# A change to a kernel

A Trainium2 kernel in raw Bass. Each change is traced through the code before it is run; then its result is given, and at the end why.

## The inputs

From the reference program:

~~~python
kernel_name = 'mk_recurrent_d2_jaxref_r8_4292d5'
~~~

The reference program's inputs, by name, type and shape:

~~~text
L0_attn_q: float32 [8, 512, 128]
L0_attn_W_query: float32 [16, 128, 8]
L0_attn_W_key: float32 [16, 128, 8]
L0_attn_W_val: float32 [16, 128, 8]
L0_attn_W_out: float32 [16, 8, 128]
L0_ffn_norm_w: float32 [128]
L0_ffn_w_macro: float32 [4, 128]
L0_ffn_w_micro: float32 [4, 2, 128]
L0_ffn_w1: float32 [8, 256, 128]
L0_ffn_w2: float32 [8, 128, 256]
L1_attn_random_phases: float32 [128]
L1_attn_W_mag: float32 [128, 128]
L1_attn_b_mag: float32 [128]
L1_attn_W_q: float32 [128, 128]
L1_attn_b_q: float32 [128]
L1_attn_ln_g: float32 [512]
L1_attn_ln_b: float32 [512]
L1_attn_W1: float32 [256, 512]
L1_attn_b1: float32 [256]
L1_attn_W2: float32 [128, 256]
L1_attn_b2: float32 [128]
L1_ffn_router_w: float32 [8, 128]
L1_ffn_w1: float32 [128, 1024]
L1_ffn_w2: float32 [1024, 128]
~~~

## The kernel

This version passes the check below. Parts that the changes do not touch are left out, as marked.

~~~python
from contextlib import ExitStack
import numpy as np
import concourse.bass as bass
from concourse import mybir
F32 = mybir.dt.float32
F32R = mybir.dt.float32r
BF16 = mybir.dt.bfloat16
ALU = mybir.AluOpType
ACT = mybir.ActivationFunctionType
AX = mybir.AxisListType
P = 128
B, S, D = 8, 512, 128
NT = S // P
H, HD = 16, 8
HJ = H // 2
PIECES = 3
Q_PART = (0, 0, 0, 1, 1, 2)
K_PART = (0, 1, 2, 0, 1, 0)
ROWS = len(Q_PART) * HD
STACK_Q = ((0, 0, 0, 3), (3 * HD, 1, 0, 2), (5 * HD, 2, 0, 1))
STACK_K = ((0, 0, 1, 3), (3 * HD, 0, 1, 2), (5 * HD, 0, 0, 1))
STACK_DMAS = 2 * (len(STACK_Q) + len(STACK_K)) + 2
E0, F0 = 8, 256
C0 = E0 * F0 // P
LOOPS = 2
GROUPS = 4
E1 = 8
G1 = 2 * D
CTX = 4
ROUND = float(1.5 * 2 ** 23)
TWO_PI_A = 6.28125
TWO_PI_B = float(2 * np.pi - 6.28125)
PI_BELOW = 3.1415925
MAG = 2.5
FIRST = dict(ident=128, wq=128, wk=128, wv=128, wr=GROUPS + E0, norm_w=1, phases=1, b_mag=1, b_q=1,
             ln_g=CTX, ln_b=CTX, lower=128, pos=S)
SECOND = dict(wo=128, w_mag=128, w_q=128, w2m=G1, wr1=E1, w1m=CTX * G1)
def columns(widths, name):
    at = 0
    for n, w in widths.items():
        if n == name:
            return slice(at, at + w)
        at += w
def build(nc, x, first, second, w1, w2, v1, v2, rows, out):
    ctx = ExitStack()
    with ctx:
        def sb(name, shape, dt=F32):
            return ctx.enter_context(nc.sbuf_tensor(name, shape, dt))
        def psum(name, shape, dt=F32):
            return ctx.enter_context(nc.psum_tensor(name, shape, dt))
        c_first = sb("c_first", [P, sum(FIRST.values())])
        c_second = sb("c_second", [P, sum(SECOND.values())])
        def f_(name):
            return c_first[:, columns(FIRST, name)]
        def g_(name):
            return c_second[:, columns(SECOND, name)]
# ... lines 57 to 61 left out
        w1_hi, w1_lo = sb("w1_hi", [P, C0 * P], F32R), sb("w1_lo", [P, C0 * P], F32R)
# ... lines 63 to 125 left out
        scr = [nc.dram_tensor(f"scr_{n}", [PIECES, 2, HD * HJ, S], BF16).ap() for n in "qk"]
        scr_m = nc.dram_tensor("scr_m", [2, PIECES * HJ, S], BF16).ap()
        zeros = nc.dram_tensor("zeros", [PIECES, HJ, S], BF16).ap()
        ps_s = psum("ps_s", [P, 4, S])
        ps_u = psum("ps_u", [P, 2, S])
        ps_y = psum("ps_y", [P, S])
        ps_m = psum("ps_m", [P, S])
        ps_u16 = ps_u[:, 0, :].bitcast(BF16)
        y_bank = (ps_y, ps_m)
        def y2_bank(ex):
            return (ps_y[:, :], ps_m[:, :], ps_u[:, 0, :], ps_u[:, 1, :])[ex % 4 if ex < 7 else 0]
        def u_bank(loop, c):
            if loop == 0 and c < HEAD_CHUNKS:
                return ps_s[:, c, :]
            ring = (ps_u[:, 0, :], ps_u[:, 1, :], ps_y[:, :])
            return ring[c % 3] if c < 12 else ring[c % 2]
        def last_bank(t):
            return ps_m if t < NT // 2 else ps_u[:, 1, :]
        def sem(name):
            return ctx.enter_context(nc.semaphore(name))
        first_in, second_in, v_in = sem("first_in"), sem("second_in"), sem("v_in")
        w_in = sem("w_in")
        x_in, stored, zeroed = sem("x_in"), sem("stored"), sem("zeroed")
# ... lines 149 to 154 left out
        for name in (
            "nstats_ok nrstd_ok nz_ok nssq_ok nzs_ok nzT_ps nT_ok qkv_ps part_ok rest_ok parts_ok v_ok "
            "scr_out stack_in x_used ssq_ok rstd_ok zs_ok z_ok zT_ps xT_ok hi_ok lo_ok lg_ps lg_ok lt_in lt_ok "
            "cw_ok u_ps h_ok y_ps yc_ok za_ok zc_ok s1_ps max_ok mp_ok mpt_ps mpt_ok m_out early_shift late_shift s2_ps p_ok "
            "pv_ps o_ok oN_ps on_ok onT_ps hT_ok att_ps gate_ok x1_ok stats_ok yn_ok ynb_ok mq_ps r_ok b_ok abs_ok head_T_ps head_xT_ok head_hi_ok head_lo_ok head_lg_ps head_u_ps tg_ok ph_ok "
            "sc_ok acc_ok inv_in mem_ok f_ps a_ok sg_in sg_ok c01_ok rot_in ri_ok sq_ok g_ps var_ok ga_ok "
            "ge_ok gT_ps gT_ok mlp_ps share_ok out_ok dve pool"
        ).split():
            body[name] = sem(name)
        numbers = sorted(int(s.num) for s in body.values())
        assert numbers[-1] - numbers[0] == len(numbers) - 1
        w = type("W", (), body)
        shifted = (w.early_shift, w.late_shift)
        ACT_SHARES = 3
        HEAD_CHUNKS = 2
        POOL_SQUARES = range(0, 6)
        UNITS = 2 * H
        ROUND_UNITS = UNITS // 2
        ORDER = [half * HJ + 2 * g + a for g in range(4) for half in range(2) for a in range(2)]
        after = {}
        for n in range(UNITS):
            r_ = n % ROUND_UNITS
            if n < ROUND_UNITS:
                at = (0, (2, 4, 6, 8)[r_] if r_ < 4 else 9 + r_)
            else:
                at = (1, (-1, -1, 3, 6, 8)[r_] if r_ < 5 else 7 + r_)
            after.setdefault(at, []).append(n)
        block = ctx.enter_context(nc.Block())
        @block.sync
        def _(e):
            def stack(in_body):
                for which in range(2):
                    e.wait_ge(w.parts_ok, which + 1)
# ... lines 188 to 192 left out
                for which in range(2):
                    for half in range(2):
                        dst = k_st if which else q_st[:, half]
                        for pattern in (STACK_K if which else STACK_Q):
                            row, first_part, step, n = pattern
# ... lines 198 to 207 left out
            def shift(r):
                e.wait_ge(w.mpt_ok, r + 1)
                e.dma_start(scr_m[r], mpt[:, :]).then_inc(w.m_out, 16)
                e.wait_ge(w.m_out, 16 * (r + 1))
                src = scr_m[r].rearrange("(p g h a) n -> p g h a n", g=2, h=2, a=2)
                for half in range(2):
                    at = 64 * half + ROWS
                    for g in range(2):
                        e.dma_start(q_st[at:at + PIECES, half, 4 * r + 2 * g:4 * r + 2 * g + 2, :], src[:, g, half]
                                    ).then_inc(shifted[r], 16)
            def gather():
                e.wait_ge(met, 4)
                e.nop().then_inc(met, -4)
                e.sem_clear(range(numbers[0], numbers[-1] + 1))
                for n in go:
                    e.sem_inc(go[n], 1)
# ... lines 224 to 233 left out
            e.dma_start(w2_sb[:, :, :], w2.rearrange("p (c d) -> p c d", c=C0)).then_inc(v_in, 16)
            e.dma_start(v2_sb[:, :, :], v2.rearrange("p (c d) -> p c d", c=E1)).then_inc(v_in, 16)
            e.wait_ge(w.stack_in, 16 * STACK_DMAS)
            e.sem_inc(stored, 16)
# ... lines 238 to 251 left out
        def meet(e, name):
            e.drain().then_inc(met, 1)
            e.wait_ge(go[name], 1)
            e.nop().then_inc(go[name], -1)
        @block.tensor
        def _(e):
            def transposed(src, dst, idt, done):
                for t in range(NT):
                    i = e.transpose(dst(t), src(t), idt)
                i.then_inc(done, 1)
            def next_T(in_body):
                e.wait_ge(w.nz_ok, 1)
                if in_body:
                    e.wait_ge(w.p_ok, 2 * 4 * NT)
                transposed(lambda t: z[:, t, :], lambda t: ps_s[:, 3, t * P:(t + 1) * P], ident, w.nzT_ps)
            def next_q():
                e.wait_ge(w.nT_ok, 1)
                e.matmul(ps_s[:, 0, :], wq, nT[:, :], start=True, stop=True).then_inc(w.qkv_ps, 1)
            def next_k():
                e.matmul(ps_s[:, 1, :], wk, nT[:, :], start=True, stop=True).then_inc(w.qkv_ps, 1)
            def next_v():
                for t in range(NT):
                    i = e.matmul(ps_s[:, 2, t * P:(t + 1) * P], nT[:, t * P:(t + 1) * P], wv, start=True, stop=True)
                i.then_inc(w.qkv_ps, 1)
            def unit(n):
                if n >= 2:
                    e.wait_ge(w.max_ok, n - 1)
                elif n:
                    e.wait_ge(w.lg_ok, 1)
                else:
                    e.wait_ge(w.h_ok, HEAD_CHUNKS)
                half, j = ORDER[n // 2] // HJ, ORDER[n // 2] % HJ
                for a in range(2):
                    t = 2 * (n % 2) + a
                    i = e.matmul(ps_s[:, t, :], q_st[:, half, j, t * P:(t + 1) * P], k_st[:, j, :],
                                 start=True, stop=True)
                i.then_inc(w.s1_ps, 1)
            def shift_rows(r):
                e.wait_ge(w.mp_ok, r + 1)
                e.wait_ge(w.h_ok, C0 * (r + 1))
                transposed(lambda t: mp[:, t, :], lambda t: ps_u16[0:PIECES * HJ, t * P:(t + 1) * P],
                           ident_b[:, :], w.mpt_ps)
            def logits(bank, done):
                for t in range(NT):
                    i = e.matmul(bank[:, t * 12:(t + 1) * 12], xT[:, t * P:(t + 1) * P], wr, start=True, stop=True)
                i.then_inc(done, 1)
            def first_chunk(u, c, low_ready, done):
                cols = slice(c * P, (c + 1) * P)
                e.matmul(u, w1_hi[:, cols], x_hi[:, :], start=True, stop=False)
                e.matmul(u, w1_lo[:, cols], x_hi[:, :], start=False, stop=False)
                if low_ready is not None:
                    e.wait_ge(low_ready, 1)
                e.matmul(u, w1_hi[:, cols], x_lo[:, :], start=False, stop=True).then_inc(done, 1)
            def head_T():
                e.wait_ge(w.nzs_ok, 1)
                transposed(lambda t: zs[:, t, :], lambda t: ps_s[:, 3, t * P:(t + 1) * P], ident, w.head_T_ps)
            def head_logits():
                e.wait_ge(w.head_xT_ok, 1)
                logits(ps_s[:, 2, :], w.head_lg_ps)
            def head_chunks():
                e.wait_ge(w.head_hi_ok, 1)
                for c in range(HEAD_CHUNKS):
                    first_chunk(u_bank(0, c), c, w.head_lo_ok if c == 0 else None, w.head_u_ps)
            def second_product(bank, n, ex, t, weights, per):
                for c in range(per):
                    m = per * ex + c
                    i = e.matmul(bank[:, t * P:(t + 1) * P], hid[:, m, t * P:(t + 1) * P], weights[:, m, :],
                                 start=c == 0, stop=c == per - 1)
                if t == NT - 1 or (n < LOOPS and ex == E0 - 1 and t == NT // 2 - 1):
                    i.then_inc(w.y_ps, 1)
            e.wait_ge(first_in, 16)
            next_T(False)
# ... lines 324 to 333 left out
            for c in range(CTX):
                e.matmul(ps_m[:, 0:G1], hid[:, 8, c * P:(c + 1) * P], w1m[:, c, :], start=c == 0, stop=False)
            e.matmul(ps_m[:, 0:G1], ones[0:1, :], rows_sb[:, 0:G1], start=False, stop=True)
            i = e.matmul(ps_m[:, G1:G1 + D], ones[0:1, :], rows_sb[:, G1:G1 + D], start=True, stop=True)
            i.then_inc(set_act, 1)
            e.wait_ge(v_in, 32)
            meet(e, "pe")
            with e.Fori(0, B):
                for loop in range(LOOPS):
                    if loop:
                        for m in after[(1, -1)]:
                            unit(m)
                        for t in range(NT):
                            e.wait_ge(w.zs_ok, t + 1)
                            i = e.transpose(ps_m[:, t * P:(t + 1) * P], zs[:, t, :], ident)
                        i.then_inc(w.zT_ps, 1)
                        e.wait_ge(w.xT_ok, 1)
                        logits(ps_m, w.lg_ps)
                        e.wait_ge(w.hi_ok, 1)
                        e.wait_ge(w.mpt_ok, 1)
                    for i_ in range(0 if loop else HEAD_CHUNKS, C0):
                        n = C0 * loop + i_
                        if i_ >= 3:
                            e.wait_ge(w.h_ok, n - 2 if i_ < 14 else n - 1)
                        first_chunk(u_bank(loop, i_), i_, w.lo_ok if n == C0 else None, w.u_ps)
                        for m in after.get((loop, i_), ()):
                            unit(m)
                    for ex in range(E0):
                        e.wait_ge(w.h_ok, C0 * loop + 2 * ex + 2)
                        if ex == 1 and loop:
                            e.wait_ge(w.lg_ok, 2)
                        if ex >= 2:
                            e.wait_ge(w.yc_ok, (E0 - 2) * loop + ex - 1)
                        if ex == E0 - 1:
                            shift_rows(loop)
                        for t in range(NT):
                            bank = last_bank(t) if ex == E0 - 1 else y_bank[ex % 2]
                            second_product(bank, loop, ex, t, w2_sb, 2)
                            if t % 2:
                                for m in after.get((loop, C0 + 2 * ex + t // 2), ()):
                                    unit(m)
                def heads(g):
                    return [(0, 2 * g), (0, 2 * g + 1), (1, 2 * g), (1, 2 * g + 1)]
                def scores(v, pair):
                    g, kt = v // NT, v % NT
                    if v == 0:
                        e.wait_ge(w.max_ok, UNITS - 1 + pair)
                        e.wait_ge(w.early_shift, 64)
                    else:
                        e.wait_ge(w.p_ok, 2 * (v - 1) + pair + 1)
                    if g == 2 and kt == 0:
                        e.wait_ge(w.late_shift, 64)
                    for a in range(2):
                        half, j = heads(g)[2 * pair + a]
                        i = e.matmul(ps_s[:, 2 * pair + a, :], k_st[:, j, kt * P:(kt + 1) * P], q_st[:, half, j, :],
                                     start=True, stop=True)
                    i.then_inc(w.s2_ps, 1)
                def values(v):
                    g, kt = v // NT, v % NT
                    e.wait_ge(w.p_ok, 2 * v + 2)
                    if kt == 0:
                        if g >= 2:
                            e.wait_ge(w.o_ok, g - 1)
                        elif g == 1:
                            e.wait_ge(w.z_ok, 2 * NT * LOOPS)
                        else:
                            e.wait_ge(w.mpt_ok, 2)
                    for a, (half, j) in enumerate(heads(g)):
                        i = e.matmul(ps_u[32 * a:32 * a + 32, g % 2, :], v_aug[:, kt * H + HJ * half + j, :],
                                     probs[:, v % 2, a, :], start=kt == 0, stop=kt == NT - 1,
                                     tile_position=(0, 32 * a))
                    i.then_inc(w.pv_ps, 1)
                def back(g):
                    e.wait_ge(w.o_ok, g + 1)
                    if g:
                        e.wait_ge(w.on_ok, g)
                    else:
                        e.wait_ge(w.z_ok, 2 * NT * LOOPS)
                    transposed(lambda t: o_sb[:, t * P:(t + 1) * P], lambda t: ps_m[:, t * P:(t + 1) * P],
                               ident, w.oN_ps)
                scores(0, 0)
                scores(0, 1)
                for v in range(4 * NT):
                    if v + 1 < 4 * NT:
                        scores(v + 1, 0)
                        scores(v + 1, 1)
                    values(v)
                    if v % NT == 1 and v > NT:
                        back(v // NT - 1)
                next_T(True)
                back(3)
                next_q()
                e.wait_ge(w.on_ok, 4)
                transposed(lambda t: on[:, t, :, :].rearrange("p g k -> p (g k)"),
                           lambda t: ps_m[:, t * P:(t + 1) * P], ident, w.onT_ps)
                e.wait_ge(w.hT_ok, 1)
                for t in range(NT):
                    i = e.matmul(ps_y[:, t * P:(t + 1) * P], hT[:, t * P:(t + 1) * P], wo, start=True, stop=True)
                i.then_inc(w.att_ps, 1)
                next_k()
                next_v()
                for t in range(NT):
                    e.wait_ge(w.yn_ok, t + 1)
                    i = e.transpose(ps_m[:, t * P:(t + 1) * P], yn[:, t, :], ident)
                i.then_inc(w.zT_ps, 1)
                e.wait_ge(w.xT_ok, LOOPS)
                e.wait_ge(w.o_ok, 4)
                e.matmul(ps_u[:, 0, :], w_mag, xT[:, :], start=True, stop=True).then_inc(w.mq_ps, 1)
                for t in range(NT):
                    i = e.matmul(ps_m[:, t * E1:(t + 1) * E1], xT[:, t * P:(t + 1) * P], wr1,
                                 start=True, stop=True)
                i.then_inc(w.lg_ps, 1)
                e.matmul(ps_u[:, 1, :], w_q, xT[:, :], start=True, stop=True).then_inc(w.mq_ps, 1)
                e.wait_ge(w.hi_ok, LOOPS)
                e.wait_ge(w.rest_ok, 2)
                e.wait_ge(w.part_ok, 2)
                for i_ in range(E1):
                    if i_ == 2:
                        e.wait_ge(w.v_ok, 1)
                    if i_ >= 4:
                        e.wait_ge(w.r_ok, i_ - 3)
                    u, cols = ps_s[:, i_ % 4, :], slice(i_ * P, (i_ + 1) * P)
                    e.matmul(u, v1_hi[:, cols], x_hi[:, :], start=True, stop=False)
                    e.matmul(u, v1_lo[:, cols], x_hi[:, :], start=False, stop=False)
                    if i_ == 0:
                        e.wait_ge(w.lo_ok, LOOPS)
                    e.matmul(u, v1_hi[:, cols], x_lo[:, :], start=False, stop=True).then_inc(w.f_ps, 1)
                def second_of(ex):
                    if ex in POOL_SQUARES:
                        e.wait_ge(w.b_ok, ex + 1)
                    else:
                        e.wait_ge(w.a_ok, ex + 1 - len(POOL_SQUARES))
                    if ex < 4:
                        e.wait_ge((w.x1_ok, w.sg_in, w.tg_ok, w.ph_ok)[ex], 1)
                    elif ex < 7:
                        e.wait_ge(w.yc_ok, (E0 - 2) * LOOPS + ex - 3)
                    else:
                        e.wait_ge(w.share_ok, 2)
                    for t in range(NT):
                        second_product(y2_bank(ex), LOOPS, ex, t, v2_sb, 1)
                second_of(0)
                second_of(1)
                e.wait_ge(w.r_ok, E1)
                e.wait_ge(w.c01_ok, 2)
                for t in range(NT):
                    for c in range(2):
                        e.matmul(ps_s[:, t, 0:G1 + 1], ctxt[:, c, t * P:(t + 1) * P], w1g[:, c, :],
                                 start=c == 0, stop=False)
                second_of(2)
                second_of(3)
                e.wait_ge(w.sq_ok, 3)
                for t in range(NT):
# ... lines 486 to 489 left out
                for t in range(NT):
                    for c in range(2, CTX):
                        i = e.matmul(ps_s[:, t, 0:G1 + 1], ctxt[:, c, t * P:(t + 1) * P], w1g[:, c, :],
                                     start=False, stop=c == CTX - 1)
                i.then_inc(w.g_ps, 1)
                second_of(4)
                second_of(5)
                for t in range(NT):
                    e.wait_ge(w.ge_ok, t + 1)
                    if t == 0:
                        e.wait_ge(w.ga_ok, NT)
                    for c in range(2):
                        i = e.transpose(ps_s[:, c, t * P:(t + 1) * P], ga[:, t, c * P:(c + 1) * P], ident)
                i.then_inc(w.gT_ps, 1)
                head_T()
                second_of(6)
                head_logits()
                e.wait_ge(w.gT_ok, 1)
                e.wait_ge(w.share_ok, 1)
                for t in range(NT):
                    for c in range(2):
                        i = e.matmul(ps_u[:, 1, t * P:(t + 1) * P], gT[:, c, t * P:(t + 1) * P], w2m[:, c, :],
                                     start=c == 0, stop=c == 1)
                i.then_inc(w.mlp_ps, 1)
                second_of(7)
                head_chunks()
                meet(e, "pe")
        @block.scalar
        def _(e):
            a = e.activation
            def next_T():
                e.wait_ge(w.nzT_ps, 1)
                e.copy(nT[:, :], ps_s[:, 3, :]).then_inc(w.nT_ok, 1)
            def next_first():
                for which in range(2):
                    e.wait_ge(w.qkv_ps, which + 1)
                    e.copy(parts[:, which, 0, :], ps_s[:, which, :]).then_inc(w.part_ok, 1)
            def next_second():
                for which in range(2):
                    e.wait_ge(w.rest_ok, which + 1)
                    e.copy(parts[:, which, 1, :], rest[:, which, :]).then_inc(w.part_ok, 1)
            def head_xT():
                e.wait_ge(w.head_T_ps, 1)
                a(xT[:, :], ps_s[:, 3, :], ACT.Copy, scale=f_("norm_w")).then_inc(w.head_xT_ok, 1)
            def weighted(n, ex, dst, bank):
                e.wait_ge(w.y_ps, (E0 + 1) * n + ex + 1)
                for t in range(NT):
                    i = a(dst[:, t, :], bank[:, t * P:(t + 1) * P], ACT.Copy, scale=cw[:, t, ex:ex + 1])
                i.then_inc(w.yc_ok, 1)
            next_T()
            next_first()
# ... lines 541 to 549 left out
            with e.Fori(0, B):
                for loop in range(LOOPS):
                    if loop:
                        e.wait_ge(w.zT_ps, 1)
                        a(xT[:, :], ps_m[:, :], ACT.Copy, scale=f_("norm_w")).then_inc(w.xT_ok, 1)
                    for i in range(C0):
                        if i == 4:
                            e.wait_ge(w.lt_in, loop + 1)
                            a(lt[:, :, :], ld[:, :, :], ACT.Tanh, scale=0.5).then_inc(w.lt_ok, 1)
                        if loop or i >= HEAD_CHUNKS:
                            e.wait_ge(w.u_ps, C0 * loop + i + 1 - HEAD_CHUNKS)
                        a(hid[:, i, :], u_bank(loop, i), ACT.Silu).then_inc(w.h_ok, 1)
                    e.wait_ge(w.cw_ok, loop + 1)
                    for ex in range(E0 - 2):
                        n = (E0 - 2) * loop + ex
                        if n >= 2:
                            e.wait_ge(w.za_ok, n - 1)
                        weighted(loop, ex, part_y[:, n % 2], y_bank[ex % 2])
                    e.wait_ge(w.mpt_ps, loop + 1)
                    if loop:
                        e.wait_ge(w.m_out, 16)
                    e.copy(mpt[:, :], ps_u16[0:PIECES * HJ, 0:S]).then_inc(w.mpt_ok, 1)
                for v in range(4 * NT):
                    if v >= 2:
                        e.wait_ge(w.pv_ps, v - 1)
                    for pair in range(2):
                        e.wait_ge(w.s2_ps, 2 * v + pair + 1)
                        a(probs[:, v % 2, 2 * pair:2 * pair + 2, :], ps_s[:, 2 * pair:2 * pair + 2, :], ACT.Exp,
                          scale=float(HD) ** -0.5).then_inc(w.p_ok, 1)
                next_T()
# ... lines 580 to 583 left out
                next_first()
                e.wait_ge(w.zT_ps, LOOPS)
                e.copy(xT[:, :], ps_m[:, :]).then_inc(w.xT_ok, 1)
                next_second()
                e.wait_ge(w.mq_ps, 1)
                a(tg, ps_u[:, 0, :], ACT.Tanh, bias=b_mag_half[:, :], scale=0.5).then_inc(w.tg_ok, 1)
                def relu(i):
                    e.wait_ge(w.f_ps, i + 1)
                    a(hid[:, i, :], ps_s[:, i % 4, :], ACT.Relu).then_inc(w.r_ok, 1)
                e.wait_ge(w.acc_ok, 1)
                a(acc[:, :], acc[:, :], ACT.Sqrt, bias=tiny[:, :], scale=MAG).then_inc(w.inv_in, 1)
                for i in range(E1):
                    relu(i)
                e.wait_ge(w.ph_ok, 2)
                a(ph_abs, phq, ACT.Abs).then_inc(w.abs_ok, 1)
                a(sq, phq, ACT.Sin).then_inc(w.sc_ok, 1)
                e.wait_ge(w.abs_ok, 1)
                a(cq, ph_abs, ACT.Sin, bias=half_pi[:, :], scale=-1.0).then_inc(w.sc_ok, 1)
                a(squares[:, 2, :], xT[:, :], ACT.Square).then_inc(w.sq_ok, 1)
                for c in range(2):
                    e.wait_ge(w.mem_ok, c + 1)
                    a(squares[:, c, :], mem[:, c, :], ACT.Square).then_inc(w.sq_ok, 1)
                e.wait_ge(w.cw_ok, LOOPS + 1)
                e.wait_ge(w.x1_ok, 1)
                base = (E0 - 2) * LOOPS
                for ex in range(ACT_SHARES):
                    n = base + ex
                    if ex:
                        e.wait_ge(w.za_ok, base)
                    weighted(LOOPS, ex, part_y[:, n % 2] if ex else gate, y2_bank(ex))
                for t in range(NT):
                    e.wait_ge(w.ga_ok, t + 1)
                    a(ga[:, t, :], ga[:, t, :], ACT.Gelu).then_inc(w.ge_ok, 1)
                e.wait_ge(w.gT_ps, 1)
                e.copy(gT[:, :, :], ps_s[:, 0:2, :]).then_inc(w.gT_ok, 1)
                e.wait_ge(w.c01_ok, 2)
                head_xT()
                e.wait_ge(w.share_ok, E1 - ACT_SHARES)
                a(gate[:, :, :], gate[:, :, :], ACT.Silu).then_inc(w.gate_ok, 1)
                meet(e, "act")
        @block.gpsimd
        def _(e):
            count = [0]
            def link(ins):
                count[0] += 1
                ins.then_inc(w.pool, 1)
                e.wait_ge(w.pool, count[0])
            def power(dst, src, scale, eps, done):
                link(e.tensor_scalar(dst, src, scale, eps, ALU.mult, ALU.add))
                e.tensor_tensor(dst, dst, minus_half[:, :], ALU.pow).then_inc(done, 1)
            def next_norms():
                e.wait_ge(w.nstats_ok, 1)
                power(rstd_n[:, :], mv_n[:, :, 1], 1.0, 1e-5, w.nrstd_ok)
                e.wait_ge(w.nssq_ok, 1)
                power(rstd_n[:, :], ssq[:, :], 1.0 / D, 1e-6, w.nrstd_ok)
# ... lines 639 to 642 left out
            with e.Fori(0, B):
                count[0] = 0
                e.tensor_copy(xin[:, :, :], x_next[:, :, :]).then_inc(w.x_used, 1)
                def accumulate(n, ex, dst, last_in):
                    e.wait_ge(w.yc_ok, n + 1)
                    link_in = e.tensor_tensor(dst[:, :, :], dst[:, :, :], part_y[:, n % 2], ALU.add)
                    link_in.then_inc(w.za_ok, 1)
                for loop in range(LOOPS):
                    if loop:
                        e.wait_ge(w.ssq_ok, 1)
                        power(rstd[:, :], ssq[:, :], 1.0 / D, 1e-6, w.rstd_ok)
                        e.wait_ge(w.zs_ok, NT)
                    for ex in range(E0 - 2):
                        n = (E0 - 2) * loop + ex
                        if ex:
                            e.wait_ge(w.za_ok, n)
                        accumulate(n, ex, z, n)
                e.wait_ge(w.z_ok, 2 * NT * LOOPS)
                e.tensor_copy(gate[:, :, :], z[:, :, :]).then_inc(w.zc_ok, 1)
                next_norms()
                e.wait_ge(w.stats_ok, 1)
                power(rstd[:, :], mv[:, :, 1], 1.0, 1e-5, w.rstd_ok)
                e.wait_ge(w.xT_ok, LOOPS)
                e.tensor_tensor(ctxt[:, 0, :], xT[:, :], cos_phi[:, :], ALU.mult).then_inc(w.c01_ok, 1)
                e.wait_ge(w.sg_in, 1)
                e.tensor_tensor(le[:, :, 0:E1], euler[:, :].rearrange("p (t x) -> p t x", t=NT),
                                ld[:, :, 0:E1], ALU.pow).then_inc(w.sg_ok, 1)
                e.tensor_tensor(ctxt[:, 1, :], xT[:, :], sin_phi[:, :], ALU.mult).then_inc(w.c01_ok, 1)
                for i in POOL_SQUARES[:4]:
# ... lines 672 to 677 left out
                for which in range(2):
                    e.wait_ge(w.part_ok, which + 3)
                    e.tensor_tensor(parts[:, which, 2, :], rest[:, which, :], parts[:, which, 1, :], ALU.subtract
                                    ).then_inc(w.parts_ok, 1)
                e.tensor_tensor(yn[:, :, :], yn[:, :, :], b2_all[:, :].unsqueeze(1).to_broadcast([P, NT, D]), ALU.add
                                ).then_inc(w.ynb_ok, 1)
                for i in POOL_SQUARES[4:]:
                    e.wait_ge(w.r_ok, i + 1)
                    e.tensor_tensor(hid[:, i, :], hid[:, i, :], hid[:, i, :], ALU.mult).then_inc(w.b_ok, 1)
                base = (E0 - 2) * LOOPS
                for ex in range(1, ACT_SHARES):
                    n = base + ex
                    if ex == 2:
                        e.wait_ge(w.var_ok, 1)
                        power(rstd[:, :], var[:, :], 1.0, 1e-5, w.rstd_ok)
                    e.wait_ge(w.yc_ok, n + 1)
                    if ex > 1:
                        e.wait_ge(w.za_ok, n - 1)
                    e.tensor_tensor(gate[:, :, :], gate[:, :, :], part_y[:, n % 2], ALU.add).then_inc(w.za_ok, 1)
                meet(e, "pool")
        @block.vector
        def _(e):
            setup = [0]
            def step(ins):
                setup[0] += 1
                ins.then_inc(set_up, 1)
                e.wait_ge(set_up, setup[0])
            tt, ts, stt = e.tensor_tensor, e.tensor_scalar, e.scalar_tensor_tensor
            count = [0]
            def link(ins):
                count[0] += 1
                ins.then_inc(w.dve, 1)
                e.wait_ge(w.dve, count[0])
            def reduce_turns(chain, x_, t_):
                chain(ts(t_, x_, float(1 / (2 * np.pi)), ROUND, ALU.mult, ALU.add))
                chain(ts(t_, t_, ROUND, None, ALU.subtract))
                chain(stt(x_, t_, -TWO_PI_A, x_, ALU.mult, ALU.add))
                chain(stt(x_, t_, -TWO_PI_B, x_, ALU.mult, ALU.add))
            def norm_stats(src, bn, m, done):
                for t in range(NT):
                    i = e.bn_stats(bn[:, t, :], src[:, t, :])
                link(i)
                for t in range(NT):
                    i = e.bn_aggr(m[:, t, :], bn[:, t, :])
                i.then_inc(done, 1)
            def norm_apply(src, dst, m, r, done):
                for t in range(NT):
                    i = ts(dst[:, t, :], src[:, t, :], m[:, t, 0:1], r[:, t:t + 1], ALU.subtract, ALU.mult)
                i.then_inc(done, 1)
            def sum_squares(done):
                for t in range(NT):
                    i = e.tensor_tensor_reduce(zs[:, t, :], z[:, t, :], z[:, t, :], 1.0, 0.0, ALU.mult,
                                               ALU.add, ssq[:, t:t + 1])
                i.then_inc(done, 1)
            def rms_apply(r, done):
                for t in range(NT):
                    i = ts(zs[:, t, :], z[:, t, :], r[:, t:t + 1], None, ALU.mult)
                i.then_inc(done, 1)
            def next_norms():
                e.wait_ge(x_in, 16)
                e.nop().then_inc(x_in, -16)
                norm_stats(x_next, bn6_n, mv_n, w.nstats_ok)
                e.wait_ge(w.nrstd_ok, 1)
                norm_apply(x_next, z, mv_n, rstd_n, w.nz_ok)
                e.wait_ge(w.nz_ok, 1)
                sum_squares(w.nssq_ok)
                e.wait_ge(w.nrstd_ok, 2)
                rms_apply(rstd_n, w.nzs_ok)
            def split_x(n, ready, hi_ok, lo_ok):
                e.wait_ge(ready, n)
                e.tensor_copy(x_hi[:, :], xT[:, :]).then_inc(hi_ok, 1)
                e.wait_ge(hi_ok, n)
                tt(x_lo[:, :], xT[:, :], x_hi[:, :].bitcast(F32), ALU.subtract).then_inc(lo_ok, 1)
            def next_rest():
                for which in range(2):
                    e.wait_ge(w.part_ok, which + 1)
                    tt(rest[:, which, :], ps_s[:, which, :], parts[:, which, 0, :], ALU.subtract
                       ).then_inc(w.rest_ok, 1)
            def next_third():
                for which in range(2):
                    e.wait_ge(w.part_ok, which + 3)
                    tt(parts[:, which, 2, :], rest[:, which, :], parts[:, which, 1, :], ALU.subtract
                       ).then_inc(w.parts_ok, 1)
            def next_v():
                e.wait_ge(w.qkv_ps, 3)
                e.tensor_copy(v_aug[:, :, 0:HD], ps_s[:, 2, :].rearrange("p (a v) -> p a v", v=HD)
                              ).then_inc(w.v_ok, 1)
# ... lines 765 to 813 left out
            def bcast(v, n):
                return v.unsqueeze(2).to_broadcast([P, NT, n])
# ... lines 816 to 830 left out
            def router0_ranks(loop):
                pair = lg[:, :, 4:12].rearrange("p t (g e) -> p t g e", e=2)
                e.wait_ge(w.lg_ok, loop + 1)
                tt(first_wins[:, :, :], pair[:, :, :, 0], pair[:, :, :, 1], ALU.is_ge)
                rank_of(lg[:, :, 0:4], 4, low4.unsqueeze(1).to_broadcast([P, NT, 4, 4]))
# ... lines 836 to 855 left out
            def max_of(n):
                e.wait_ge(w.s1_ps, n + 1)
                t = 2 * (n % 2)
                e.tensor_reduce(smax[:, t:t + 2, n // 2], ps_s[:, t:t + 2, :], AX.X, ALU.max).then_inc(w.max_ok, 1)
            def negated_maxima(r):
                e.wait_ge(w.max_ok, ROUND_UNITS * (r + 1))
                if r:
                    e.wait_ge(w.mpt_ps, r)
                sm = smax[:, :, HJ * r:HJ * (r + 1)]
                link(ts(mp[:, :, 0:HJ], sm, -1.0, None, ALU.mult))
                link(stt(mrest[:, :, :], sm, -1.0, mp[:, :, 0:HJ], ALU.mult, ALU.subtract))
                link(e.tensor_copy(mp[:, :, HJ:2 * HJ], mrest[:, :, :]))
                tt(mp[:, :, 2 * HJ:3 * HJ], mrest[:, :, :], mp[:, :, HJ:2 * HJ], ALU.subtract
                   ).then_inc(w.mp_ok, 1)
            with e.Fori(0, B):
                count[0] = 0
                for loop in range(LOOPS):
                    if loop:
                        split_x(1, w.xT_ok, w.hi_ok, w.lo_ok)
                    router0_a(loop)
                    first_unit = ROUND_UNITS * loop + loop
                    max_of(first_unit)
                    router0_ranks(loop)
                    max_of(first_unit + 1)
                    router0_b(loop)
                    for n in range(first_unit + 2, ROUND_UNITS * (loop + 1)):
                        max_of(n)
                    negated_maxima(loop)
                    e.wait_ge(w.za_ok, (E0 - 2) * (loop + 1))
                    e.wait_ge(w.cw_ok, loop + 1)
                    for ex in range(E0 - 2, E0):
                        for t in range(NT):
                            if ex == E0 - 2 and t == 0:
                                e.wait_ge(w.y_ps, (E0 + 1) * loop + ex + 1)
                            if ex == E0 - 1:
                                e.wait_ge(w.z_ok, 2 * NT * loop + NT)
                                e.wait_ge(w.y_ps, (E0 + 1) * loop + ex + 1 + t // (NT // 2))
                            bank = last_bank(t) if ex == E0 - 1 else y_bank[ex % 2]
                            stt(z[:, t, :], bank[:, t * P:(t + 1) * P], cw[:, t, ex:ex + 1], z[:, t, :],
                                ALU.mult, ALU.add).then_inc(w.z_ok, 1)
                    e.wait_ge(w.z_ok, 2 * NT * (loop + 1))
                    if loop == 0:
                        sum_squares(w.ssq_ok)
                        max_of(ROUND_UNITS)
                        e.wait_ge(w.rstd_ok, 1)
                        for t in range(NT):
                            ts(zs[:, t, :], z[:, t, :], rstd[:, t:t + 1], None, ALU.mult).then_inc(w.zs_ok, 1)
                for g in range(4):
                    e.wait_ge(w.pv_ps, NT * (g + 1))
                    if g:
                        e.wait_ge(w.oN_ps, g)
                    e.tensor_copy(o_sb[:, :], ps_u[:, g % 2, :]).then_inc(w.o_ok, 1)
                    e.wait_ge(w.oN_ps, g + 1)
                    src = ps_m[:, :].rearrange("p (a k) -> p a k", k=32)
# ... lines 910 to 932 left out
                split_x(LOOPS, w.xT_ok, w.hi_ok, w.lo_ok)
                e.wait_ge(w.lg_ps, LOOPS)
                ts(ld[:, :, 0:E1], ps_m[:, 0:NT * E1].rearrange("p (t x) -> p t x", t=NT), -1.0, None, ALU.mult
                   ).then_inc(w.sg_in, 1)
# ... lines 937 to 942 left out
                e.wait_ge(w.mq_ps, 2)
                stt(phq, ps_u[:, 1, :], f_("b_q"), phi[:, :], ALU.add, ALU.add).then_inc(w.ph_ok, 1)
                e.wait_ge(w.ph_ok, 1)
                reduce_turns(link, phq, turns)
                ts(phq, phq, PI_BELOW, -PI_BELOW, ALU.min, ALU.max).then_inc(w.ph_ok, 1)
                def squared(i):
                    e.wait_ge(w.r_ok, i + 1)
                    tt(hid[:, i, :], hid[:, i, :], hid[:, i, :], ALU.mult).then_inc(w.a_ok, 1)
# ... lines 951 to 967 left out
                rk = rank_of(lg[:, :, 0:E1], E1, low8.unsqueeze(1).to_broadcast([P, NT, E1, E1]))
                link(stt(cw[:, :, :], rk, 1.5, lg[:, :, 0:E1], ALU.is_lt, ALU.mult))
                link(e.tensor_reduce(wsum[:, :], cw[:, :, :], AX.X, ALU.add))
                link(ts(wsum[:, :], wsum[:, :], 1e-20, None, ALU.add))
                link(e.reciprocal(wsum[:, :], wsum[:, :]))
                tt(cw[:, :, :], cw[:, :, :], bcast(wsum[:, :], E1), ALU.mult).then_inc(w.cw_ok, 1)
                squared(6)
                squared(7)
                e.wait_ge(w.g_ps, 1)
                link(e.tensor_copy(stat[:, :, :], ps_s[:, :, G1:G1 + 2]))
                link(tt(var[:, :], stat[:, :, 0], stat[:, :, 0], ALU.mult))
                tt(var[:, :], stat[:, :, 1], var[:, :], ALU.subtract).then_inc(w.var_ok, 1)
                e.wait_ge(w.rstd_ok, 3)
                for t in range(NT):
                    stt(ga[:, t, :], ps_s[:, t, 0:G1], rstd[:, t:t + 1], b1_all[:, :], ALU.mult, ALU.add
                        ).then_inc(w.ga_ok, 1)
                def share(ex):
                    if ex == ACT_SHARES:
                        e.wait_ge(w.za_ok, (E0 - 2) * LOOPS + ACT_SHARES - 1)
                        e.wait_ge(w.cw_ok, LOOPS + 1)
                    else:
                        e.wait_ge(w.share_ok, ex - ACT_SHARES)
                    e.wait_ge(w.y_ps, (E0 + 1) * LOOPS + ex + 1)
                    for t in range(NT):
                        i = stt(gate[:, t, :], y2_bank(ex)[:, t * P:(t + 1) * P], cw[:, t, ex:ex + 1],
                                gate[:, t, :], ALU.mult, ALU.add)
                    i.then_inc(w.share_ok, 1)
                share(3)
                split_x(1, w.head_xT_ok, w.head_hi_ok, w.head_lo_ok)
                for ex in range(4, 7):
                    share(ex)
                e.wait_ge(stored, 16)
                e.nop().then_inc(stored, -16)
                e.wait_ge(w.mlp_ps, 1)
                e.wait_ge(w.ynb_ok, 1)
                link(tt(of, ps_u[:, 1, :], ynf, ALU.add))
                share(7)
                e.wait_ge(w.gate_ok, 2)
                link(tt(of, of, gf, ALU.mult))
                tt(of, of, x1f, ALU.add).then_inc(w.out_ok, 1)
                meet(e, "dve")
_INPUTS = ("x", "first", "second", "w1", "w2", "v1", "v2", "rows")
def _layouts(i):
    a = {k: np.asarray(v) for k, v in i.items()}
    by_half = lambda v: v.reshape(2, HJ, D, HD).transpose(2, 0, 3, 1).reshape(D, D)
    column = lambda v: v.reshape(-1, P).T
    first = dict(
# ... lines 1015 to 1017 left out
        wv=a["L0_attn_W_val"].transpose(1, 0, 2).reshape(D, D),
        wr=np.concatenate([a["L0_ffn_w_macro"], a["L0_ffn_w_micro"].reshape(E0, D)]).T,
        norm_w=column(a["L0_ffn_norm_w"]),
        phases=column(a["L1_attn_random_phases"]),
# ... lines 1022 to 1028 left out
def kernel(**inputs):
# ... lines 1030 to 1056 left out
    for name in _INPUTS:
        v = np.ascontiguousarray(arrays[name])
        sent[f"in_{name}"] = v
        args.append(nc.dram_tensor(f"in_{name}", v.shape, mybir.dt.from_np(v.dtype), kind="ExternalInput").ap())
    args.append(nc.dram_tensor("out_0", (B, S, D), F32, kind="ExternalOutput").ap())
# ... lines 1062 to 1064 left out
~~~

## The check

Each version is built for the chip and then run in the instruction-level simulator with its race detector on. The run must end, and the outputs must be finite and agree with the reference within bounds. A version can fail by a data race, a semaphore race, a deadlock, NaN or inf, wrong values, a read of memory that it has not written, or a refusal by the build. The simulator fills memory that was never written with NaN and refuses most reads of bytes that still belong to an earlier tile. The race detector takes semaphore waits and drains, with what follows from them, as order. Queue order serves between TensorE's matmuls and transposes, except in the row-tile case below; on another engine it does not order a compute instruction's write after an earlier compute instruction's read, whatever the distance. It also counts as data races, when nothing orders them, two engines on one PSUM bank and 32-partition quadrant, reads included; two matmuls from different row tiles of one tiling mode into one bank and quadrant; and two Pool instructions in which different Q7 cores both read or both write the same 16 partitions, the cores being counted from each operand's start partition. A wait on an engine's compute instruction covers its earlier compute instructions. Most reads of SBUF or PSUM bytes last written under another tensor's name are refused, padding included.

## Change 1, to the kernel above

~~~diff
--- before.py
+++ after.py
@@ -135,8 +135,8 @@
         def y2_bank(ex):
             return (ps_y[:, :], ps_m[:, :], ps_u[:, 0, :], ps_u[:, 1, :])[ex % 4 if ex < 7 else 0]
         def u_bank(loop, c):
-            if loop == 0 and c < HEAD_CHUNKS:
-                return ps_s[:, c, :]
+            if loop == 0 and c < 3:
+                return ps_s[:, (0, 1, 3)[c], :]
             ring = (ps_u[:, 0, :], ps_u[:, 1, :], ps_y[:, :])
             return ring[c % 3] if c < 12 else ring[c % 2]
         def last_bank(t):
@@ -165,8 +165,9 @@
         assert numbers[-1] - numbers[0] == len(numbers) - 1
         w = type("W", (), body)
         shifted = (w.early_shift, w.late_shift)
+        DVE_SHARES = 3
         ACT_SHARES = 3
-        HEAD_CHUNKS = 2
+        HEAD_CHUNKS = 4
         POOL_SQUARES = range(0, 6)
         UNITS = 2 * H
         ROUND_UNITS = UNITS // 2
@@ -175,7 +176,7 @@
         for n in range(UNITS):
             r_ = n % ROUND_UNITS
             if n < ROUND_UNITS:
-                at = (0, (2, 4, 6, 8)[r_] if r_ < 4 else 9 + r_)
+                at = (0, (4, 5, 6, 8)[r_] if r_ < 4 else 9 + r_)
             else:
                 at = (1, (-1, -1, 3, 6, 8)[r_] if r_ < 5 else 7 + r_)
             after.setdefault(at, []).append(n)
@@ -278,8 +279,9 @@
                     e.wait_ge(w.max_ok, n - 1)
                 elif n:
                     e.wait_ge(w.lg_ok, 1)
+                    e.wait_ge(w.h_ok, 3)
                 else:
-                    e.wait_ge(w.h_ok, HEAD_CHUNKS)
+                    e.wait_ge(w.h_ok, 2)
                 half, j = ORDER[n // 2] // HJ, ORDER[n // 2] % HJ
                 for a in range(2):
                     t = 2 * (n % 2) + a
@@ -353,8 +355,9 @@
                         e.wait_ge(w.mpt_ok, 1)
                     for i_ in range(0 if loop else HEAD_CHUNKS, C0):
                         n = C0 * loop + i_
-                        if i_ >= 3:
-                            e.wait_ge(w.h_ok, n - 2 if i_ < 14 else n - 1)
+                        if loop or i_ >= 6:
+                            if i_ >= 3:
+                                e.wait_ge(w.h_ok, n - 2 if i_ < 14 else n - 1)
                         first_chunk(u_bank(loop, i_), i_, w.lo_ok if n == C0 else None, w.u_ps)
                         for m in after.get((loop, i_), ()):
                             unit(m)
@@ -362,8 +365,10 @@
                         e.wait_ge(w.h_ok, C0 * loop + 2 * ex + 2)
                         if ex == 1 and loop:
                             e.wait_ge(w.lg_ok, 2)
-                        if ex >= 2:
-                            e.wait_ge(w.yc_ok, (E0 - 2) * loop + ex - 1)
+                        if 2 <= ex < E0 - DVE_SHARES + 2:
+                            e.wait_ge(w.yc_ok, (E0 - DVE_SHARES) * loop + ex - 1)
+                        elif ex >= 2:
+                            e.wait_ge(w.z_ok, NT * (DVE_SHARES * loop + ex - 1 - E0 + DVE_SHARES))
                         if ex == E0 - 1:
                             shift_rows(loop)
                         for t in range(NT):
@@ -395,7 +400,7 @@
                         if g >= 2:
                             e.wait_ge(w.o_ok, g - 1)
                         elif g == 1:
-                            e.wait_ge(w.z_ok, 2 * NT * LOOPS)
+                            e.wait_ge(w.z_ok, DVE_SHARES * NT * LOOPS)
                         else:
                             e.wait_ge(w.mpt_ok, 2)
                     for a, (half, j) in enumerate(heads(g)):
@@ -408,7 +413,7 @@
                     if g:
                         e.wait_ge(w.on_ok, g)
                     else:
-                        e.wait_ge(w.z_ok, 2 * NT * LOOPS)
+                        e.wait_ge(w.z_ok, DVE_SHARES * NT * LOOPS)
                     transposed(lambda t: o_sb[:, t * P:(t + 1) * P], lambda t: ps_m[:, t * P:(t + 1) * P],
                                ident, w.oN_ps)
                 scores(0, 0)
@@ -466,7 +471,7 @@
                     if ex < 4:
                         e.wait_ge((w.x1_ok, w.sg_in, w.tg_ok, w.ph_ok)[ex], 1)
                     elif ex < 7:
-                        e.wait_ge(w.yc_ok, (E0 - 2) * LOOPS + ex - 3)
+                        e.wait_ge(w.yc_ok, (E0 - DVE_SHARES) * LOOPS + ex - 3)
                     else:
                         e.wait_ge(w.share_ok, 2)
                     for t in range(NT):
@@ -504,6 +509,7 @@
                 head_T()
                 second_of(6)
                 head_logits()
+                second_of(7)
                 e.wait_ge(w.gT_ok, 1)
                 e.wait_ge(w.share_ok, 1)
                 for t in range(NT):
@@ -511,7 +517,7 @@
                         i = e.matmul(ps_u[:, 1, t * P:(t + 1) * P], gT[:, c, t * P:(t + 1) * P], w2m[:, c, :],
                                      start=c == 0, stop=c == 1)
                 i.then_inc(w.mlp_ps, 1)
-                second_of(7)
+                e.wait_ge(w.share_ok, 4)
                 head_chunks()
                 meet(e, "pe")
         @block.scalar
@@ -560,8 +566,8 @@
                             e.wait_ge(w.u_ps, C0 * loop + i + 1 - HEAD_CHUNKS)
                         a(hid[:, i, :], u_bank(loop, i), ACT.Silu).then_inc(w.h_ok, 1)
                     e.wait_ge(w.cw_ok, loop + 1)
-                    for ex in range(E0 - 2):
-                        n = (E0 - 2) * loop + ex
+                    for ex in range(E0 - DVE_SHARES):
+                        n = (E0 - DVE_SHARES) * loop + ex
                         if n >= 2:
                             e.wait_ge(w.za_ok, n - 1)
                         weighted(loop, ex, part_y[:, n % 2], y_bank[ex % 2])
@@ -605,7 +611,7 @@
                     a(squares[:, c, :], mem[:, c, :], ACT.Square).then_inc(w.sq_ok, 1)
                 e.wait_ge(w.cw_ok, LOOPS + 1)
                 e.wait_ge(w.x1_ok, 1)
-                base = (E0 - 2) * LOOPS
+                base = (E0 - DVE_SHARES) * LOOPS
                 for ex in range(ACT_SHARES):
                     n = base + ex
                     if ex:
@@ -652,12 +658,12 @@
                         e.wait_ge(w.ssq_ok, 1)
                         power(rstd[:, :], ssq[:, :], 1.0 / D, 1e-6, w.rstd_ok)
                         e.wait_ge(w.zs_ok, NT)
-                    for ex in range(E0 - 2):
-                        n = (E0 - 2) * loop + ex
+                    for ex in range(E0 - DVE_SHARES):
+                        n = (E0 - DVE_SHARES) * loop + ex
                         if ex:
                             e.wait_ge(w.za_ok, n)
                         accumulate(n, ex, z, n)
-                e.wait_ge(w.z_ok, 2 * NT * LOOPS)
+                e.wait_ge(w.z_ok, DVE_SHARES * NT * LOOPS)
                 e.tensor_copy(gate[:, :, :], z[:, :, :]).then_inc(w.zc_ok, 1)
                 next_norms()
                 e.wait_ge(w.stats_ok, 1)
@@ -684,7 +690,7 @@
                 for i in POOL_SQUARES[4:]:
                     e.wait_ge(w.r_ok, i + 1)
                     e.tensor_tensor(hid[:, i, :], hid[:, i, :], hid[:, i, :], ALU.mult).then_inc(w.b_ok, 1)
-                base = (E0 - 2) * LOOPS
+                base = (E0 - DVE_SHARES) * LOOPS
                 for ex in range(1, ACT_SHARES):
                     n = base + ex
                     if ex == 2:
@@ -881,19 +887,17 @@
                     for n in range(first_unit + 2, ROUND_UNITS * (loop + 1)):
                         max_of(n)
                     negated_maxima(loop)
-                    e.wait_ge(w.za_ok, (E0 - 2) * (loop + 1))
+                    e.wait_ge(w.za_ok, (E0 - DVE_SHARES) * (loop + 1))
                     e.wait_ge(w.cw_ok, loop + 1)
-                    for ex in range(E0 - 2, E0):
+                    for ex in range(E0 - DVE_SHARES, E0):
                         for t in range(NT):
-                            if ex == E0 - 2 and t == 0:
-                                e.wait_ge(w.y_ps, (E0 + 1) * loop + ex + 1)
-                            if ex == E0 - 1:
-                                e.wait_ge(w.z_ok, 2 * NT * loop + NT)
-                                e.wait_ge(w.y_ps, (E0 + 1) * loop + ex + 1 + t // (NT // 2))
+                            if ex > E0 - DVE_SHARES:
+                                e.wait_ge(w.z_ok, NT * (DVE_SHARES * loop + ex - E0 + DVE_SHARES))
+                            e.wait_ge(w.y_ps, (E0 + 1) * loop + ex + 1 + (t // (NT // 2) if ex == E0 - 1 else 0))
                             bank = last_bank(t) if ex == E0 - 1 else y_bank[ex % 2]
                             stt(z[:, t, :], bank[:, t * P:(t + 1) * P], cw[:, t, ex:ex + 1], z[:, t, :],
                                 ALU.mult, ALU.add).then_inc(w.z_ok, 1)
-                    e.wait_ge(w.z_ok, 2 * NT * (loop + 1))
+                    e.wait_ge(w.z_ok, DVE_SHARES * NT * (loop + 1))
                     if loop == 0:
                         sum_squares(w.ssq_ok)
                         max_of(ROUND_UNITS)
@@ -983,7 +987,7 @@
                         ).then_inc(w.ga_ok, 1)
                 def share(ex):
                     if ex == ACT_SHARES:
-                        e.wait_ge(w.za_ok, (E0 - 2) * LOOPS + ACT_SHARES - 1)
+                        e.wait_ge(w.za_ok, (E0 - DVE_SHARES) * LOOPS + ACT_SHARES - 1)
                         e.wait_ge(w.cw_ok, LOOPS + 1)
                     else:
                         e.wait_ge(w.share_ok, ex - ACT_SHARES)
@@ -994,14 +998,13 @@
                     i.then_inc(w.share_ok, 1)
                 share(3)
                 split_x(1, w.head_xT_ok, w.head_hi_ok, w.head_lo_ok)
-                for ex in range(4, 7):
+                for ex in range(4, E1):
                     share(ex)
                 e.wait_ge(stored, 16)
                 e.nop().then_inc(stored, -16)
                 e.wait_ge(w.mlp_ps, 1)
                 e.wait_ge(w.ynb_ok, 1)
                 link(tt(of, ps_u[:, 1, :], ynf, ALU.add))
-                share(7)
                 e.wait_ge(w.gate_ok, 2)
                 link(tt(of, of, gf, ALU.mult))
                 tt(of, of, x1f, ALU.add).then_inc(w.out_ok, 1)
~~~

### Trace

1. The diff, hunk by hunk.
- `u_bank`: loop 0 chunks 0, 1, 2 go to ps_s banks 0, 1, 3; chunk 3 falls to the ring.
- `DVE_SHARES = 3`, `HEAD_CHUNKS = 4`.
- `after`: round 0 units 0 to 3 move to chunks 4, 5, 6, 8.
- `unit`: h_ok 2 in place of `HEAD_CHUNKS`, and a new h_ok 3 for unit 1.
- Chunk loop: loop 0 skips the h_ok wait below i_ = 6.
- Expert loop: yc_ok and z_ok waits renumbered.
- `values`, `back`: z_ok 24 in place of 16.
- `second_of`: yc_ok base 10.
- `second_of(7)` moves before the gT_ok wait; share_ok 4 is added before `head_chunks()`.
- ACT and Pool: five accumulated experts per loop, base 10.
- DVE: experts 5, 6, 7 into z; `share` counts; share(7) moves before the mlp wait.

2. Head chunks. c = 0, 1, 2 write ps_s banks 0, 1, 3 and c = 3 writes ring[0], ps_u bank 0. Is each bank free in the body?
- Banks 0 and 1 held gT's transposes, read by ACT before gT_ok, which PE waits on.
- Bank 3 held head_T. ACT reads it into xT, and `head_hi_ok` comes from a DVE copy that waits `head_xT_ok`. PE waits `head_hi_ok`.
- Bank 2 keeps the head logits, which is why it is skipped.
- ps_u bank 0 was y2_bank(2), then y2_bank(6). share(6) is its last reader and is the fourth increment of share_ok (experts 3, 4, 5, 6). `e.wait_ge(w.share_ok, 4)` closes that.

3. Head results into the next trip. ACT takes i = 0 to 3 without a u_ps wait. PE ends with `meet`, whose drain precedes the gather and ACT's go, so the four chunks are complete. `head_u_ps` has no waiter in the printed code. u_ps gets 12 increments in loop 0; for i = 4 ACT waits 1, for i = 15 it waits 12, and for loop 1 i = 0 it waits 13. The counts match.

4. Ring in loop 0.
- Chunk 4 uses ps_u bank 1 without a wait. Its last reader was `link(tt(of, ps_u[:, 1, :], ...))`, before DVE's meet.
- Chunk 5 uses ps_y; its last reader was share(7), also before the meet.
- Chunk 6 returns to ps_u bank 0 and waits h_ok 4, which is Silu of chunk 3.
- Chunk 7 waits 5, covering chunk 4; chunk 8 waits 6, covering chunk 5.
- Chunk 12 waits 10, covering chunk 9; chunk 14 waits 13, covering chunk 12.

No overwrite precedes its reader.

5. Units. Unit 0 writes ps_s 0 and 1 after h_ok 2, so both Silus have read. Unit 1 writes 2 and 3 after lg_ok 1 (logits read) and h_ok 3 (chunk 2 read from bank 3). Units 2 and 3 wait max_ok 1 and 2. Could the delay to chunk 5 make a cycle? ACT stops at i = 4 for lt_in. The lines that increment lt_in (in router0_a or router0_b) are partly left out. Even if lt_in came after max_of(1), unit 1 needs only three Silus and lg_ok, and chunks 4 and 5 need no h_ok. Nothing waits back.

6. Expert loop on PE.
- ex = 2 to 6 wait yc_ok 5·loop + ex − 1. For ex = 6 in loop 0 that is 5, the fifth weighted read (ex 4, ps_y). In loop 1 it is 10.
- ex = 7 waits z_ok 4·(3·loop + 1): 4, then 16, which is DVE's four reads of ex 5 in ps_m. Its t = 2, 3 use ps_u bank 1, last read by Silu of chunk 15, covered by h_ok 16 or 32.

Does the z_ok wait deadlock against `shift_rows`, which comes after it? DVE reaches ex 5 after negated_maxima, all units having been issued by chunk index 16, and after za_ok 5 from Pool. Pool needs yc 5, which ACT gives before waiting mpt_ps. The wait is met.

7. DVE's z chain. y_ps gains 9 per loop. The waits are 6, 7, 8, 9 for ex 5, 6 and the two halves of 7; in loop 1 they are 15, 16, 17, 18. z_ok waits are 4 before ex 6 and 8 before ex 7, then 12; loop 1 has 16, 20, 24. Each read-after-write on z[:, t] is closed by them. ex 5 starts after za_ok 5 or 10, so Pool's last write is complete. Pool's first write in loop 1 waits zs_ok 4, after DVE's reads of z.

8. part_y slots. n = 5 uses slot 1, waiting za_ok 4, which covers accumulation 3. n = 6 waits 5, covering 4. In the last block n = 10 goes to gate, n = 11 to slot 1 and n = 12 to slot 0 after za_ok 10. Pool's gate adds wait yc_ok 12 and 13, raising za_ok to 11 and 12. share(3) waits 10 + 2 = 12. `second_of` 4, 5, 6 wait yc_ok 11, 12, 13, the reads of ps_y, ps_m and ps_u bank 0.

9. Later users. Pool's gate copy, `values` g = 1 and `back(0)` wait z_ok 24 = 3·4·2, the full total. In loop 1 PE's first chunks use ps_u 0, ps_u 1 and ps_y after zs_ok and mpt_ok 1; zs follows every z_ok of loop 0, so DVE's reads of ps_y, ps_m and ps_u 1 have ended.

10. Moved second_of(7). It waits a_ok 2 and share_ok 2; share(4) has then read ps_y, its bank. Does share(4) depend on later PE work? DVE runs share(3), then split_x on head_xT_ok, which needs gT_ps and head_T, both already issued. No cycle. share(7) waits y_ps 18 + 8 = 26, given before the mlp product, and does not need mlp_ps. The fifth share_ok meets ACT's `E1 - ACT_SHARES` = 5. mlp writes ps_u 1 after share_ok 1, when share(3) has read that bank. While DVE reads ps_u 1 for `of`, head chunk 3 writes bank 0, a different bank; the Trainium skill's PSUM page makes the hazard one of bank and quadrant.

11. Setup head. The calls before the loop are in left-out lines. The printed setup products use ps_m, and none touches ps_u bank 0. Bank 3 of ps_s passes through head_xT there too. Left-out DVE lines could carry a stale count, but no printed line shows one.

12. Weighing. No printed place gives a fault. The riskiest new access is head chunk 3 in ps_u bank 0 beside share(6), closed by `e.wait_ge(w.share_ok, 4)` and, on the next trip, by the h_ok 4 wait of chunk 6. The forecast is that the version passes, with the left-out lines as the remaining doubt.

Verdict before the run: it passes the check (chance of passing: 86 in 100).

### Result

The version passed the check.

## Why change 1 passed

A near version deadlocked:

~~~text
DeadlockException: Deadlock detected!
simulate(): machine quiescent with 24 timeline(s) still parked — deadlock:
  core 0 I-107: parked on SemWait { wait: SyncWait { sync_type: semaphore, id: 155, ant_name: Some("mpt_ok"), wait_mode: sem_ge_imm, wait_value: Some(1), wait_reg: None }, receive_overhead_ns: 0 }
  core 0 I-1123: parked on SemWait { wait: SyncWait { sync_type: semaphore, id: 154, ant_name: Some("mpt_ps"), wait_mode: sem_ge_imm, wait_value: Some(1), wait_reg: None }, receive_overhead_ns: 8 }
[cut]
~~~

From that version to this one:

~~~diff
--- before.py
+++ after.py
@@ -177,5 +177,5 @@
             r_ = n % ROUND_UNITS
             if n < ROUND_UNITS:
-                at = (0, (2, 4, 6, 8)[r_] if r_ < 4 else 9 + r_)
+                at = (0, (4, 5, 6, 8)[r_] if r_ < 4 else 9 + r_)
             else:
                 at = (1, (-1, -1, 3, 6, 8)[r_] if r_ < 5 else 7 + r_)
@@ -275,7 +275,4 @@
                     i = e.matmul(ps_s[:, 2, t * P:(t + 1) * P], nT[:, t * P:(t + 1) * P], wv, start=True, stop=True)
                 i.then_inc(w.qkv_ps, 1)
-            def keep_busy(bank, n):
-                for _ in range(n):
-                    e.matmul(bank, w1_hi[:, 0:P], w1_hi[:, 0:S], start=True, stop=True)
             def unit(n):
                 if n >= 2:
@@ -349,6 +346,4 @@
                         for m in after[(1, -1)]:
                             unit(m)
-                        e.wait_ge(w.mpt_ok, 1)
-                        keep_busy(ps_u[:, 0, :], 8)
                         for t in range(NT):
                             e.wait_ge(w.zs_ok, t + 1)
@@ -443,5 +438,4 @@
                 next_k()
                 next_v()
-                keep_busy(ps_s[:, 3, :], 10)
                 for t in range(NT):
                     e.wait_ge(w.yn_ok, t + 1)
~~~

The easiest place to break is the table that hangs score units on chunk indices. With `HEAD_CHUNKS = 4`, loop 0 runs `range(0 if loop else HEAD_CHUNKS, C0)`, so indices 4 to 15, and `after.get((loop, i_), ())` silently skips any key below 4. The version keeps unit 0 with `(4, 5, 6, 8)[r_]`. The remaining keys, 13 to 24, fall in chunks 13 to 15 or in the expert loop.

The near version has `(2, 4, 6, 8)[r_]`: unit 0 sits at (0, 2), which is never reached. Only 15 of 16 units of round 0 raise `s1_ps`, so `max_of(15)`, which needs 16, cannot pass. `negated_maxima(0)` and the z updates behind it never run. PE therefore likely parks at `z_ok` 4 for ex 7, just before `shift_rows(0)`; that wait is in the cut part. So `mpt_ps` stays 0, which is the ACT wait in the message, and `mpt_ok` stays 0, which is most likely `shift(0)` on the sync queue.

The deciding rule comes from the code: every unit must have a key that the loop visits. In the passing kernel `HEAD_CHUNKS = 2` made index 2 the first one visited.

On a chip. No chip run of this version is shown, and a pass in the simulator leaves that open.

The trace in hindsight. The verdict was right, but no step checked the deciding point: that key (0, 4) lies inside the range that now starts at 4. Step 1 lists the new keys, and step 5 tests the units' waits and a cycle, not whether each unit is issued.

Step 6 is false in "all units having been issued by chunk index 16": unit 15 has key 9 + 15 = 24, which is ex 4 after t = 1. Its conclusion stands, since that precedes ex 5 and the `z_ok` wait of ex 7. Recounting the other `u_ps`, `y_ps`, `z_ok` and `share_ok` values gives the trace's numbers. Step 1 is loose in two places: only units 0 and 1 of round 0 move, since units 2 and 3 keep keys 6 and 8, and the expert loop's `z_ok` wait for ex 7 is new, not renumbered.

Steps 5 and 11 rested on left-out lines (`lt_in`, the setup); the pass settles both for the simulator.

To carry over. When a change raises the first index of a loop that looks up work in a table with a default, check that every key of the table is still visited, then count the semaphore increments against the waits.
